# A change to a kernel

A Trainium2 kernel in raw Bass. Each change is traced through the code before it is run; then its result is given, and at the end why.

## The inputs

From the reference program:

~~~python
kernel_name = 'mk_decoder_postln_d1_seqx_r2_4d4750'
~~~

The reference program's inputs, by name, type and shape:

~~~text
x: float32 [16, 256, 512]
ctx_1024: float32 [16, 256, 512]
mask_BxSxS2_ik1: int32 [16, 256, 256]
L0_attn_Wq: float32 [1024, 512]
L0_attn_bq: float32 [1024]
L0_attn_Wk: float32 [1024, 512]
L0_attn_bk: float32 [1024]
L0_attn_Wv: float32 [1024, 512]
L0_attn_bv: float32 [1024]
L0_attn_Wo: float32 [512, 1024]
L0_attn_bo: float32 [512]
L0_xattn_Wv: float32 [512, 64]
L0_xattn_Wk: float32 [512, 64]
L0_xattn_Wq: float32 [512, 64]
L0_xattn_Wo: float32 [64, 512]
L0_xattn_bo: float32 [512]
L0_ffn_gate_weight: float32 [32, 512]
L0_ffn_gate_up_proj: float32 [32, 768, 512]
L0_ffn_down_proj: float32 [32, 512, 384]
~~~

## The kernel

This version passes the check below. Parts that the changes do not touch are left out, as marked.

~~~python
import concourse.bass as bass
from concourse import mybir
from contextlib import ExitStack
import math
F32 = mybir.dt.float32
F16 = mybir.dt.float16
I32 = mybir.dt.int32
ALU = mybir.AluOpType
ACT = mybir.ActivationFunctionType
AX = mybir.AxisListType
P = 128
B, S, D = 16, 256, 512
N = B * S
H, DK = 16, 64
E = H * DK
DC = D // P
EC = E // P
TT = S // P
NX, TOP, CAP, F = 32, 8, 512, 384
FC = F // P
CC = CAP // P
XD = 64
WGU = DC * 2 * F
WDN = FC * D
EPS = 1e-5
LOG_P_SCALE = math.log(4096.0)
SCORE = 1.0 / 8.0
W_SCALE = 256.0
P_SCALE = 4096.0
HV = DK + 1
PT = 4
PARTS = ((0, 0), (0, 1), (1, 0))
LOW, HIGH = 32, CAP // 32
QUARTERS = P // LOW
ROUND = 1.5 * 2 ** 28
HALF_CODE = N // 2
def count(b, per, c=0):
    return b * per + c
def past(eng, sem, value):
    if isinstance(value, int) and value <= 0:
        return
    eng.wait_ge(sem, value)
def wait_apart(eng, sem, value, held, times):
    if not isinstance(value, int):
        value = eng.snap(eng.to_reg(value))
    eng.wait_ge(held, times)
    past(eng, sem, value)
def waits_apart(eng, held, times, *waits):
    waits = [(sem, value if isinstance(value, int) else eng.snap(eng.to_reg(value))) for sem, value in waits]
    for sem, value in waits:
        eng.wait_ge(held, times)
        past(eng, sem, value)
def build(nc, xT, x_rows, ctxT, mask, wqT, wkT, wvT, woT, bq, bk, bv, bo,
          x_wv, x_wk, x_wq, x_wo, x_bo, gateT, wguT, wdnT, out):
    ctx = ExitStack()
    with ctx:
        def sb(name, shape, dt=F32):
            return ctx.enter_context(nc.sbuf_tensor(name, shape, dt))
        def sem(name):
            return ctx.enter_context(nc.semaphore(name))
        x2_rows = nc.dram_tensor("x2_rows", [N, D + NX], F32, kind="Internal").ap()
        acc_rows = nc.dram_tensor("acc_rows", [N + CAP, D], F32, kind="Internal").ap()
        XQ, XK, XV = slice(0, XD), slice(XD, 3 * XD), slice(3 * XD, 4 * XD)
        XG = slice(4 * XD, 4 * XD + NX)
        arena_wo = sb("arena_wo", [P, 3 * 2 * DC * E + 2 * EC * D], F16)
        arena_w = arena_wo[:, 0:3 * 2 * DC * E]
        arena_o = arena_wo[:, 3 * 2 * DC * E:]
        wqkv = arena_w[:, :].rearrange("p (w s c n) -> p w s c n", w=3, s=2, c=DC)
        wo = arena_o[:, :].rearrange("p (s c n) -> p s c n", s=2, c=EC)
        wx = sb("wx", [P, 2, DC, 4 * XD + NX], F16)
        wxo = sb("wxo", [P, 2, D], F16)
# ... lines 72 to 75 left out
        ident = sb("ident", [P, P])
        before = sb("before", [P, P], F16)
        ones = sb("ones", [P, P], F16)
        count_i = sb("count_i", [P, LOW + HIGH + TT], I32)
        token = sb("token", [P, TT])
        code = sb("code", [P, TT])
        low_no = sb("low_no", [P, LOW], F16)
        high_no = sb("high_no", [P, HIGH], F16)
# ... lines 84 to 106 left out
        xr, z, x1, x2 = (arena_r[:, k] for k in range(4))
        x2_parts = x1[:, :, :].rearrange("p t n -> p (t n)").bitcast(F16).rearrange("p (t s n) -> p t s n", t=TT, s=2)
        before_f32 = z[:, 0, 0:P]
        stats1 = sb("stats1", [P, TT, 6])
        mv1 = sb("mv1", [P, TT, 2])
        ve1 = sb("ve1", [P, TT])
        rstd1 = sb("rstd1", [P, TT])
        stats2 = sb("stats2", [P, TT, 6])
        mv2 = sb("mv2", [P, TT, 2])
        ve2 = sb("ve2", [P, TT])
# ... lines 117 to 121 left out
        x1T = sb("x1T", [P, 2, DC, S], F16)
        q2 = sb("q2", [P, 2, S], F16)
        k2 = sb("k2", [P, 2, S], F16)
        v2 = sb("v2", [P, 2, TT, XD], F16)
        p2 = sb("p2", [P, TT, S])
# ... lines 127 to 129 left out
        rden2 = sb("rden2", [P, TT])
        p2T = sb("p2T", [P, 2, 2, S], F16)
        o2 = sb("o2", [P, 2, S], F16)
        x2T = stage[:, 1, 1024:2048].bitcast(F16).rearrange("p (t m n) -> p t m n", t=TT, m=2 * DC)
        top_l = sb("top_l", [P, TT, 8])
        neg_l = sb("neg_l", [P, TT])
        ex = sb("ex", [P, TT, NX])
# ... lines 137 to 141 left out
        sel = sb("sel", [P, TT, NX], F16)
        sel_sum = sb("sel_sum", [P, 2, NX], F16)
# ... lines 144 to 146 left out
        place32 = sb("place32", [P, TT * NX])
        low_neg = sb("low_neg", [P, TT * NX], F16)
        high_one = sb("high_one", [P, TT * NX], F16)
        hots = stage[:, 1, 2048:4096].bitcast(F16)
        hot_low = hots[:, 0:TT * NX * LOW].rearrange("p (n a) -> p n a", a=LOW)
        hot_high = hots[:, TT * NX * LOW:TT * NX * (LOW + HIGH)].rearrange("p (n a) -> p n a", a=HIGH)
        slots = sb("slots", [P, NX, HIGH])
# ... lines 154 to 166 left out
                                         .rearrange("p (g t) -> p g t", g=GROUPS) for k in range(8, 12))
        NW = WGU + WDN
# ... lines 169 to 174 stand in the diff
        xg_parts = arena_p[:, :].bitcast(F16).rearrange("p (b c n) -> p b c n", b=2, c=CC)[:, :, :, 0:2 * D]
        xgT = [a[:, 0:2 * DC * CAP].rearrange("p (m n) -> p m n", m=2 * DC) for a in (arena_v, arena_x)]
# ... lines 177 to 179 left out
        bank = [ctx.enter_context(nc.psum_tensor(f"bank{i}", [P, 512], F32)) for i in range(8)]
        ps_qk = bank[0]
        ps_v = bank[1]
        ps_s = (bank[2:4], bank[4:6])
        ps_o = bank[6][:, 0:4 * HV].rearrange("p (g d) -> p g d", g=4)
        ps_x = bank[7]
        ps_gate = bank[7][:, 0:TT * NX].rearrange("p (t e) -> p t e", t=TT)
        ps_pos = bank[7][:, 0:TT * NX]
# ... lines 188 to 198 stand in the diff
        ld_w = [sem("ld_w0"), sem("ld_w1")]
        ld_setup = [sem(f"ld_setup{k}") for k in range(6)]
# ... lines 201 to 205 left out
        qk_mm, qk_hi, qk_lo = sem("qk_mm"), sem("qk_hi"), sem("qk_lo")
        s_mm, s_maxd, s_negd = sem("s_mm"), sem("s_maxd"), sem("s_negd")
        e_done, p_hi, p_lo = sem("e_done"), sem("p_hi"), sem("p_lo")
        p_turned = [sem(f"p_turned{k}") for k in range(PT)]
        v_mm, v_hi, v_lo = sem("v_mm"), sem("v_hi"), sem("v_lo")
        pv_mm, o_rden, o_done = sem("pv_mm"), sem("o_rden"), sem("o_done")
        o_hi, o_lo, o_turned = sem("o_hi"), sem("o_lo"), sem("o_turned")
        bv_hi, bv_lo, bv_mm, bo_done = sem("bv_hi"), sem("bv_lo"), sem("bv_mm"), sem("bo_done")
        wo_mm, xb_done = sem("wo_mm"), sem("xb_done")
        ln1, ln1_rstd, x1_done, x1b_done = sem("ln1"), sem("ln1_rstd"), sem("x1_done"), sem("x1b_done")
        x1t_mm, x1t_hi, x1t_lo = sem("x1t_mm"), sem("x1t_hi"), sem("x1t_lo")
        ct_hi, ct_lo = sem("ct_hi"), sem("ct_lo")
        kv_mm, kv_hi, kv_lo = sem("kv_mm"), sem("kv_hi"), sem("kv_lo")
        q2_mm, q2_hi, q2_lo = sem("q2_mm"), sem("q2_hi"), sem("q2_lo")
        s2_mm, mask_done, s2_dve = sem("s2_mm"), sem("mask_done"), sem("s2_dve")
        e2_done, r2_done, p2_done = sem("e2_done"), sem("r2_done"), sem("p2_done")
        t2_mm, t2_hi, t2_lo = sem("t2_mm"), sem("t2_hi"), sem("t2_lo")
        pv2_mm, o2_hi, o2_lo = sem("pv2_mm"), sem("o2_hi"), sem("o2_lo")
        out2_mm = sem("out2_mm")
        ln2, ln2_rstd, x2_done = sem("ln2"), sem("ln2_rstd"), sem("x2_done")
# ... lines 226 to 231 stand in the diff
        table = sem("table")
        from_done, cur_done = sem("from_done"), sem("cur_done")
# ... lines 234 to 236 left out
        ew_hi, ew_lo_gu, ew_lo_dn = sem("ew_hi"), sem("ew_lo_gu"), sem("ew_lo_dn")
# ... lines 238 to 249 left out
        N_CONST, N_CONSTV = 12, 7
        Q0, K0, V0, Q1, K1, V1, Q2, K2, O0, O1, X3, XO = range(12)
        SETUP = 12
        EH, EQ = E // 2, E // 4
        PIECES = {Q0: (0, 0, EQ), Q1: (0, EQ, EQ), Q2: (0, EH, EH), K0: (1, 0, EQ), K1: (1, EQ, EQ), K2: (1, EH, EH),
# ... lines 255 to 283 left out
        def rounds_apart(ramp, work, drain):
            ramp()
# ... lines 286 to 292 stand in the diff
            return ap[bass.ds(b * S, S), :].rearrange("(t p) n -> p t n", p=P)
        block = ctx.enter_context(nc.Block())
        @block.sync
        def _(sp):
# ... lines 297 to 299 left out
            def columns(n):
                w, at, width = PIECES[n]
# ... lines 302 to 332 left out
            def load_expert(e, place):
                sp.dma_start(stage[:, place, 0:WGU].rearrange("p (c f) -> p c f", c=DC),
                             wguT[e].rearrange("(c p) f -> p c f", p=P)).then_inc(ld_w[place], 16)
                sp.dma_start(stage[:, place, WGU:NW].rearrange("p (c n) -> p c n", c=FC),
                             wdnT[e].rearrange("(c p) n -> p c n", p=P)).then_inc(ld_w[place], 16)
# ... lines 338 to 375 left out
            def turn_x2(u):
                past(sp, gate_mm, u)
                sp.wait_ge(parts_hi, count(u, 1, 1))
                sp.wait_ge(parts_lo, count(u, 1, 1))
                for k in range(TT):
                    sp.dma_start_transpose(x2T[:, k], x2_parts[:, k].rearrange("p s n -> p (s n)")).then_inc(x2_turned, 16)
            def store_parts(u):
                sp.wait_ge(parts_lo, count(u, 1, 1))
                sp.dma_start(rows_of(x2_rows[:, 0:D], u), x1[:, :, :]).then_inc(st_parts, 16)
            def load_first():
                sp.wait_ge(pv_mm, B * EC)
# ... lines 387 to 395 stand in the diff
                turn_probs(0, 1)
# ... lines 397 to 480 left out
            def drain():
# ... lines 482 to 491 left out
                turn_x2(B - 2)
# ... lines 493 to 499 stand in the diff
                store_weights(B - 1)
            rounds_apart(ramp, work, drain)
            def turn_tokens(e, k, landed):
                used = count(e, FC, -FC)
# ... lines 504 to 511 left out
            def turn_first():
# ... lines 513 to 519 stand in the diff
            def next_but_one(e, place):
                sp.wait_ge(ew_lo_gu, count(e, 1, 1))
                sp.wait_ge(ew_lo_dn, count(e, 1, 1))
                load_expert(e + 2, place)
# ... lines 524 to 544 left out
        def _(pe):
            def split_mm(out_ap, lhs, rhs, chunks):
                for n, (a, c) in enumerate(PARTS):
                    for i in range(chunks):
                        mm = pe.matmul(out_ap, lhs(a, i), rhs(c, i),
                                       start=(n == 0 and i == 0), stop=(n == 2 and i == chunks - 1))
                return mm
            def half_mm(bank, lhs, rhs, chunks):
                per = chunks // 2
                for n, (a, c) in enumerate(PARTS):
                    for i in range(per):
                        for h in range(2):
                            mm = pe.matmul(bank[h * XD:(h + 1) * XD, 0:S], lhs(a, h * per + i), rhs(c, h * per + i),
                                           start=(n == 0 and i == 0), stop=(n == 2 and i == per - 1),
                                           skip_group_check=True)
                return mm
# ... lines 561 to 615 left out
            def project(b, t, head):
                if t == 0:
                    pe.wait_ge(o_turned, count(b, EC // 2 * 16, EC // 2 * 16))
                    if head:
                        pe.wait_ge(v_lo, count(b + 1, 4, 4))
                    else:
                        pe.wait_ge(x1t_lo, count(b - 1, TT, 1))
                else:
                    pe.wait_ge(ln1, count(b, 7, t))
                split_mm(ps_v[:, :], lambda a, i: oT[:, i // 2, 4 * (i % 2) + 2 * a + t, :],
# ... lines 626 to 639 stand in the diff
                pe.wait_ge(ln1, count(b, 7, TT))
                if isinstance(b, int) and b == 0:
                    pe.wait_ge(w_split_lo, SETUP)
                split_mm(ps_v[:, 0:S], lambda a, i: wx[:, a, i, XK],
                         lambda c, i: ct[:, c, i, :], DC)
                for t in range(TT):
                    mm = split_mm(ps_v[:, S + t * XD:S + (t + 1) * XD],
                                  lambda a, i: ct[:, a, i, t * P:(t + 1) * P], lambda c, i: wx[:, c, i, XV], DC)
# ... lines 648 to 697 stand in the diff
                pe.wait_ge(rt, count(b, RT, CODED))
                if route:
                    pe.wait_ge(ln2, count(b + 1, 7, TT))
                for e in range(NX):
                    for t in range(TT):
# ... lines 703 to 708 stand in the diff
                              start=True, stop=True).then_inc(warm, 1)
            def free_scores():
                pe.wait_ge(e_done, 2 * B * EC)
# ... lines 712 to 891 left out
            def drain():
# ... lines 893 to 906 left out
                keep_warm(WARM_ROUTE[0])
                cross_weigh(B - 2)
# ... lines 909 to 935 stand in the diff
            pe.wait_ge(warm, WARM_START)
            rounds(pe, ramp, work, drain)
            def up_gate(e, k, turned):
                pe.wait_ge(xg_turned[k], turned)
                pe.wait_ge(ew_lo_gu, count(e, 1, 1))
# ... lines 941 to 981 left out
        def _(act):
# ... lines 983 to 1020 left out
            def values_hi(b, g):
# ... lines 1022 to 1025 left out
                nc.scalar.activation(v[:, 0, t, half * H // 2:(half + 1) * H // 2, 0:DK],
                                     ps_v[:, :].rearrange("p (h d) -> p h d", d=DK), ACT.Copy,
                                     scale=1.0 / W_SCALE).then_inc(v_hi, 1)
            def split_bv():
                act.wait_ge(ld_bias, 48)
                nc.scalar.activation(bv_parts[:, 0, :], bqkv[:, 2, :], ACT.Copy, scale=W_SCALE).then_inc(bv_hi, 1)
            def x1_hi(b, t):
# ... lines 1033 to 1039 stand in the diff
                nc.scalar.activation(ct[:, 0, :, :], ct32[:, :, :], ACT.Copy).then_inc(ct_hi, 1)
            def kv2_hi(b):
                act.wait_ge(kv_mm, count(b, 1, 1))
                past(act, pv2_mm, count(b, 1))
                nc.scalar.activation(k2[:, 0, :], ps_v[:, 0:S], ACT.Copy, scale=1.0 / W_SCALE).then_inc(kv_hi, 1)
                nc.scalar.activation(v2[:, 0].rearrange("p t n -> p (t n)"), ps_v[:, S:S + TT * XD], ACT.Copy,
                                     scale=1.0 / W_SCALE).then_inc(kv_hi, 1)
# ... lines 1047 to 1053 stand in the diff
                    ins = nc.scalar.activation(p2[:, t, :], p2[:, t, :], ACT.Exp, bias=n2[:, t:t + 1],
                                               accum_out=den2[:, t:t + 1])
                ins.then_inc(e2_done, 1)
# ... lines 1057 to 1068 stand in the diff
            def weights_hi(e, k, part, place, loads):
                if part == GU:
# ... lines 1071 to 1083 stand in the diff
                act.wait_ge(qk_mm, B * EC)
                act.wait_ge(v_mm, B * 4)
# ... lines 1086 to 1268 left out
            def drain():
# ... lines 1270 to 1282 left out
                o2_high(B - 2)
                parts_high(B - 2)
# ... lines 1285 to 1299 stand in the diff
            def expert(e, k, ahead, loads):
                if ahead:
                    weights_hi(e + 1, 1 - k, GU, k, loads)
                for f in range(FC):
# ... lines 1304 to 1330 left out
        def _(dve):
            vec = nc.vector
            def low(dst, src, hi, scale=1.0):
                return vec.scalar_tensor_tensor(out=dst, in0=src, scalar=scale, in1=hi, op0=ALU.mult, op1=ALU.subtract)
# ... lines 1335 to 1381 left out
            def residual1(b, t):
                dve.wait_ge(wo_mm, count(b, TT, t + 1))
                if t == 0:
                    dve.wait_ge(xb_done, count(b, 1, 1))
                    past(dve, x1b_done, count(b, 1))
                    past(dve, ln2, count(b, 7))
                vec.scalar_tensor_tensor(out=z[:, t, :], in0=ps_v[:, :], scalar=1.0 / W_SCALE, in1=xr[:, t, :],
                                         op0=ALU.mult, op1=ALU.add).then_inc(ln1, 1)
            def moments(b, rows, stats, mv, ve, ln, before_it):
                for t in range(TT):
                    dve.wait_ge(ln, count(b, 7, t + 1))
                    vec.bn_stats(stats[:, t, :], rows[:, t, :]).then_inc(ln, 1)
                for t in range(TT):
                    wait_apart(dve, ln, count(b, 7, TT + t + 1), s_constv, N_CONSTV)
                    vec.bn_aggr(mv[:, t, :], stats[:, t, :]).then_inc(ln, 1)
                past(dve, before_it, count(b, 1))
                dve.wait_ge(ln, count(b, 7, 6))
                vec.tensor_scalar(ve[:, :], mv[:, :, 1], EPS, None, ALU.add).then_inc(ln, 1)
            def norm1(b):
                for t in range(TT):
                    if t == 0:
                        dve.wait_ge(ln1_rstd, count(b, 1, 1))
                        past(dve, st_parts, count(b, 16))
                        past(dve, x2_turned, count(b, TT * 16))
                    vec.scalar_tensor_tensor(out=x1[:, t, :], in0=z[:, t, :], scalar=mv1[:, t, 0:1],
                                             in1=rstd1[:, t:t + 1].to_broadcast([P, D]),
# ... lines 1408 to 1414 stand in the diff
                low(ct[:, 1, :, :], ct32[:, :, :], ct[:, 0, :, :]).then_inc(ct_lo, 1)
            def kv2_lo(b):
                dve.wait_ge(kv_hi, count(b, 2, 2))
                low(k2[:, 1, :], ps_v[:, 0:S], k2[:, 0, :], 1.0 / W_SCALE).then_inc(kv_lo, 1)
                low(v2[:, 1].rearrange("p t n -> p (t n)"), ps_v[:, S:S + TT * XD],
# ... lines 1420 to 1431 stand in the diff
                dve.wait_ge(s2_dve, count(b, 3, 2))
                vec.tensor_scalar(n2[:, :], m2[:, :], -1.0, None, ALU.mult).then_inc(s2_dve, 1)
# ... lines 1434 to 1451 stand in the diff
                    if t == 0:
                        dve.wait_ge(ln2_rstd, count(b, 1, 1))
                        past(dve, st_x2, count(b, 16))
                        past(dve, parts_lo, count(b, 1))
                    vec.tensor_scalar(x2[:, t, :], x1[:, t, :], mv2[:, t, 0:1], rstd2[:, t:t + 1],
                                      ALU.subtract, ALU.mult).then_inc(x2_done, 1)
            def step(b, n):
                past(dve, rt, count(b, RT, n))
            def parts_low(b):
                dve.wait_ge(parts_hi, count(b, 1, 1))
                vec.tensor_tensor(x2_parts[:, :, 1, :], x2[:, :, :], x2_parts[:, :, 0, :], ALU.subtract).then_inc(parts_lo, 1)
# ... lines 1463 to 1469 stand in the diff
                by_row = lambda ap: ap.unsqueeze(2).to_broadcast([P, TT, NX])
                dve.wait_ge(rt_exp, count(b, 1, 1))
                vec.reciprocal(rden_l[:, :], den_l[:, :]).then_inc(rt, 1)
                step(b, 4)
                vec.tensor_tensor(pr[:, :, :], ex[:, :, :], by_row(rden_l[:, :]), ALU.mult).then_inc(rt, 1)
# ... lines 1475 to 1485 left out
            def share(b):
# ... lines 1487 to 1489 left out
                vec.reciprocal(w_rsum[:, :], w_sum[:, :]).then_inc(rt, 1)
                step(b, 13)
                past(dve, st_w, count(b, 16))
                vec.scalar_tensor_tensor(out=w32[:, :, :], in0=pr[:, :, :], scalar=1.0 / W_SCALE, in1=by_row(w_rsum[:, :]),
# ... lines 1494 to 1505 stand in the diff
            def tell_low(b):
                step(b, 18)
                past(dve, slot_mm, count(b, 1))
                vec.tensor_tensor(hot_low[:, :, :], low_no[:, :].unsqueeze(1).to_broadcast([P, TT * NX, LOW]),
                                  low_neg[:, :].unsqueeze(2).to_broadcast([P, TT * NX, LOW]), ALU.is_equal).then_inc(rt, 1)
            def tell_high(b):
                vec.tensor_tensor(hot_high[:, :, :], high_no[:, :].unsqueeze(1).to_broadcast([P, TT * NX, HIGH]),
                                  high_one[:, :].unsqueeze(2).to_broadcast([P, TT * NX, HIGH]), ALU.is_equal).then_inc(rt, 1)
                vec.tensor_scalar(code[:, :], token[:, :], float(HALF_CODE), -2.0 * HALF_CODE - 1.0, ALU.is_gt, ALU.mult)\
                   .then_inc(rt, 1)
                step(b, 21)
                vec.tensor_tensor(code[:, :], code[:, :], token[:, :], ALU.add).then_inc(rt, 1)
                step(b, 22)
                for t in range(TT):
                    at = slice(t * NX, (t + 1) * NX)
                    vec.tensor_scalar(hot_high[:, at, :], hot_high[:, at, :], code[:, t:t + 1], None, ALU.mult).then_inc(rt, 1)
                vec.tensor_scalar(token[:, :], token[:, :], float(TT * P), None, ALU.add).then_inc(rt, 1)
            def add_slots(b):
                dve.wait_ge(slot_mm, count(b, 1, 1))
                if isinstance(b, int) and b == 0:
# ... lines 1526 to 1531 stand in the diff
                dve.wait_ge(slot_done, B)
                for q in range(QUARTERS):
                    vec.tensor_copy(slot_code[q * LOW:(q + 1) * LOW, at, :],
# ... lines 1535 to 1547 left out
                vec.tensor_copy(idx_from[:, at, :], tok0[:, at, :]).then_inc(table, 1)
                vec.tensor_tensor(idx_to[:, at, :], tok0[:, at, :], tok[:, at, :], ALU.add).then_inc(table, 1)
            def weights_lo(e, k, part, place, n, done):
                dve.wait_ge(ew_hi, count(e, 2, n))
# ... lines 1552 to 1557 stand in the diff
                weights_lo(e, k, slice(WGU, NW), place, 2, ew_lo_dn)
# ... lines 1559 to 1740 left out
            def drain():
# ... lines 1742 to 1754 left out
                q2_low(B - 2)
                heads_out(B - 1, 5)
                masked(B - 2)
# ... lines 1758 to 1811 stand in the diff
                if ahead:
                    gate_up_lo(e + 1, 1 - k, k)
                for f in range(FC):
# ... lines 1815 to 1847 left out
        def _(pool):
# ... lines 1849 to 1902 left out
            def normalise2(b):
                pool.wait_ge(r2_done, count(b, 1, 1))
                gp.tensor_tensor(p2[:, :, :], p2[:, :, :], rden2[:, :].unsqueeze(2).to_broadcast([P, TT, S]), ALU.mult)\
                  .then_inc(p2_done, 1)
# ... lines 1907 to 2029 left out
            def drain():
# ... lines 2031 to 2039 left out
                mask_rows(B - 1)
# ... lines 2041 to 2047 stand in the diff
            def column(dst, k, src, e, done):
# ... lines 2049 to 2114 left out
    rows = lambda m: a(m).reshape(N, -1)
# ... lines 2116 to 2131 left out
~~~

## The check

Each version is built for the chip and then run in the instruction-level simulator with its race detector on. The run must end, and the outputs must be finite and agree with the reference within bounds. A version can fail by a data race, a semaphore race, a deadlock, NaN or inf, wrong values, a read of memory that it has not written, or a refusal by the build. The simulator fills memory that was never written with NaN and refuses most reads of bytes that still belong to an earlier tile.

## Change 1, to the kernel above

~~~diff
--- before.py
+++ after.py
@@ -169,6 +169,8 @@
         ew = arena_w[:, 0:4 * NW].rearrange("p (b s n) -> p b s n", b=2, s=2)
         ew_gu = ew[:, :, :, 0:WGU].rearrange("p b s (c f) -> p b s c f", c=DC)
         ew_dn = ew[:, :, :, WGU:NW].rearrange("p b s (c n) -> p b s c n", c=FC)
+        second_gu = arena_o[:, 0:2 * WGU].bitcast(F32)
+        second_dn = arena_w[:, 4 * NW + 2 * FC * CAP:4 * NW + 2 * FC * CAP + 2 * WDN].bitcast(F32)
         hT = arena_w[:, 4 * NW:4 * NW + 2 * FC * CAP].rearrange("p (s f n) -> p s f n", s=2, f=FC)
         y = arena_o[:, :].bitcast(F32).rearrange("p (b c n) -> p b c n", b=2, c=CC)
         xg = arena_p[:, :].rearrange("p (b c n) -> p b c n", b=2, c=CC)
@@ -188,11 +190,15 @@
         ps_slot = bank[7][0:LOW, :].rearrange("p (e h) -> p e h", e=NX)
         ps_h = (bank[0:2], bank[2:4])
         ps_y = bank[4:8]
+        ps_x1_last, ps_x2_last = (bank[4], bank[5]), (bank[2], bank[4])
+        ps_x_last = bank[6]
+        ps_gate_last = ps_x_last[:, 0:TT * NX].rearrange("p (t e) -> p t e", t=TT)
+        ps_slot_last = bank[0][0:LOW, :].rearrange("p (e h) -> p e h", e=NX)
         FIRST = (slice(0, 2), slice(2, NX))
         ps_warm = bank[3]
         WARM_START = 16
-        WARM_ROUTE = (10, 12, 16)
-        WARM = (16, 16)
+        WARM_ROUTE = (10, 12)
+        WARM = (10, 14)
         WARM_FIRST = 24
         s_const = sem("s_const")
         s_constv = sem("s_constv")
@@ -226,6 +232,8 @@
         st_x2 = sem("st_x2")
         parts_hi, parts_lo, st_parts, x2_turned = sem("parts_hi"), sem("parts_lo"), sem("st_parts"), sem("x2_turned")
         gate_mm, rt_exp, rt = sem("gate_mm"), sem("rt_exp"), sem("rt")
+        x2t_mm, x2t_hi, x2t_lo = sem("x2t_mm"), sem("x2t_hi"), sem("x2t_lo")
+        told, slot_last = sem("told"), sem("slot_last")
         pos_mm, slot_mm, slot_done = sem("pos_mm"), sem("slot_mm"), sem("slot_done")
         st_w = sem("st_w")
         warm = sem("warm")
@@ -286,7 +294,14 @@
             for r in range(4, B):
                 work(r)
             drain()
-        x1_bank = (ps_v, ps_x)
+        def last(b):
+            return isinstance(b, int) and b == B - 1
+        def x1_bank(b, t):
+            return (ps_x1_last if last(b) else (ps_v, ps_x))[t]
+        def cross_bank(b):
+            return ps_x_last if last(b) else ps_x
+        def gate_bank(b):
+            return ps_gate_last if last(b) else ps_gate
         def cols(r):
             return bass.ds(r * S, S)
         def rows_of(ap, b):
@@ -387,9 +402,11 @@
                 sp.wait_ge(o_turned, B * EC // 2 * 16)
                 load_expert(0, 0)
             def load_second():
-                sp.wait_ge(ew_lo_gu, 1)
-                sp.wait_ge(ew_lo_dn, 1)
-                load_expert(1, 0)
+                sp.wait_ge(wo_mm, B * TT)
+                sp.dma_start(second_gu.rearrange("p (c f) -> p c f", c=DC),
+                             wguT[1].rearrange("(c p) f -> p c f", p=P)).then_inc(ld_w[0], 16)
+                sp.dma_start(second_dn.rearrange("p (c n) -> p c n", c=FC),
+                             wdnT[1].rearrange("(c p) n -> p c n", p=P)).then_inc(ld_w[0], 16)
             def ramp():
                 turn_probs(0, 0)
                 cross_pieces()
@@ -493,7 +510,6 @@
                 store_parts(B - 2)
                 store_x2(B - 2)
                 load_second()
-                turn_x2(B - 1)
                 store_weights(B - 2)
                 store_x2(B - 1)
                 store_parts(B - 1)
@@ -513,7 +529,8 @@
                 for c in range(CC):
                     sp.wait_ge(ld_first[c], 16)
                     sp.dma_start_transpose(xgT[0][:, :, c * P:(c + 1) * P], xg_parts[:, 0, c, :]).then_inc(xg_turned[0], 16)
-            sp.wait_ge(slot_mm, B)
+            sp.wait_ge(slot_mm, B - 1)
+            sp.wait_ge(slot_last, 1)
             turn_first()
             load_expert(2, 1)
             turn_tokens(1, 1, 64)
@@ -626,14 +643,16 @@
                          lambda c, i: wo[:, c, i, :], EC).then_inc(wo_mm, 1)
             def turn_x1(b, t, fill):
                 pe.wait_ge(x1_done, count(b, TT, t + 1))
-                if t == 0:
+                if last(b):
+                    pe.wait_ge(e_done, 2 * B * EC)
+                elif t == 0:
                     pe.wait_ge(kv_lo, count(b, 2, 2))
                 elif fill:
                     pe.wait_ge(rt_exp, count(b - 1, 1, 1))
                 else:
                     pe.wait_ge(bo_done, 1)
                 for c in range(DC):
-                    mm = pe.transpose(x1_bank[t][:, c * P:(c + 1) * P], x1[:, t, c * P:(c + 1) * P], ident[:, :])
+                    mm = pe.transpose(x1_bank(b, t)[:, c * P:(c + 1) * P], x1[:, t, c * P:(c + 1) * P], ident[:, :])
                 mm.then_inc(x1t_mm, 1)
             def ctx_kv(b):
                 pe.wait_ge(ct_lo, count(b, 1, 1))
@@ -648,50 +667,64 @@
                 mm.then_inc(kv_mm, 1)
             def cross_q(b, fill):
                 pe.wait_ge(x1t_lo, count(b, TT, TT))
-                if fill:
+                if last(b):
+                    pe.wait_ge(o_done, B * EC)
+                elif fill:
                     pe.wait_ge(rt, count(b - 1, RT, POS_READ))
-                half_mm(ps_x, lambda a, i: wx[:, a, i, XQ], lambda c, i: x1T[:, c, i, :], DC).then_inc(q2_mm, 1)
+                half_mm(cross_bank(b), lambda a, i: wx[:, a, i, XQ], lambda c, i: x1T[:, c, i, :], DC).then_inc(q2_mm, 1)
             def cross_scores(b):
                 pe.wait_ge(q2_lo, count(b, 1, 1))
                 pe.wait_ge(kv_lo, count(b, 2, 1))
                 pe.wait_ge(s_const, N_CONST)
                 for t in range(TT):
-                    mm = split_mm(ps_x[:, t * S:(t + 1) * S], lambda a, i: q2[:, a, t * P:(t + 1) * P],
+                    mm = split_mm(cross_bank(b)[:, t * S:(t + 1) * S], lambda a, i: q2[:, a, t * P:(t + 1) * P],
                                   lambda c, i: k2[:, c, :], 1)
                 mm.then_inc(s2_mm, 1)
             def cross_turn(b):
                 pe.wait_ge(p2_done, count(b, 1, 1))
                 for c in range(2):
                     for t in range(TT):
-                        mm = pe.transpose(ps_x[:, c * S + t * P:c * S + (t + 1) * P],
+                        mm = pe.transpose(cross_bank(b)[:, c * S + t * P:c * S + (t + 1) * P],
                                           p2[:, t, c * P:(c + 1) * P], ident[:, :])
                 mm.then_inc(t2_mm, 1)
             def cross_weigh(b):
                 pe.wait_ge(t2_lo, count(b, 1, 1))
-                half_mm(ps_x, lambda a, i: v2[:, a, i, :], lambda c, i: p2T[:, c, i, :], 2).then_inc(pv2_mm, 1)
+                half_mm(cross_bank(b), lambda a, i: v2[:, a, i, :], lambda c, i: p2T[:, c, i, :], 2).then_inc(pv2_mm, 1)
             def cross_project(b, t):
                 if t == 0:
                     pe.wait_ge(o2_lo, count(b, 1, 1))
                 else:
                     pe.wait_ge(ln2, count(b, 7, t))
                 pe.wait_ge(s_const, N_CONST)
-                split_mm(ps_x[:, :], lambda a, i: o2[:, a, t * P:(t + 1) * P], lambda c, i: wxo[:, c, :], 1)\
+                split_mm(cross_bank(b)[:, :], lambda a, i: o2[:, a, t * P:(t + 1) * P], lambda c, i: wxo[:, c, :], 1)\
                     .then_inc(out2_mm, 1)
+            def turn_last(t):
+                pe.wait_ge(x2_done, count(B - 1, TT, t + 1))
+                pe.wait_ge(x1t_lo, B * TT)
+                for c in range(DC):
+                    mm = pe.transpose(ps_x2_last[t][:, c * P:(c + 1) * P], x2[:, t, c * P:(c + 1) * P], ident[:, :])
+                mm.then_inc(x2t_mm, 1)
             def gate(b, fill):
-                if fill:
-                    pe.wait_ge(slot_done, count(b - 1, 1, 1))
-                pe.wait_ge(x2_turned, count(b, TT * 16, TT * 16))
+                if last(b):
+                    pe.wait_ge(ln2, count(b, 7, TT))
+                else:
+                    if fill:
+                        pe.wait_ge(slot_done, count(b - 1, 1, 1))
+                    pe.wait_ge(x2_turned, count(b, TT * 16, TT * 16))
                 for t in range(TT):
-                    mm = split_mm(ps_gate[:, t, :], lambda a, i: x2T[:, t, a * DC + i, :],
+                    if last(b):
+                        pe.wait_ge(x2t_lo, t + 1)
+                    mm = split_mm(gate_bank(b)[:, t, :], lambda a, i: x2T[:, t, a * DC + i, :],
                                   lambda c, i: wx[:, c, i, XG], DC)
                 mm.then_inc(gate_mm, 1)
             def positions(b, route):
                 if route:
                     pe.wait_ge(x1t_lo, count(b + 1, TT, TT))
                 pe.wait_ge(rt, count(b, RT, 11))
+                place = ps_x_last if last(b) else ps_pos
                 for t in range(TT):
-                    pe.matmul(ps_pos[:, t * NX:(t + 1) * NX], before[:, :], sel[:, t, :], start=True, stop=False)
-                    mm = pe.matmul(ps_pos[:, t * NX:(t + 1) * NX], ones[:, :], sel_sum[:, t, :],
+                    pe.matmul(place[:, t * NX:(t + 1) * NX], before[:, :], sel[:, t, :], start=True, stop=False)
+                    mm = pe.matmul(place[:, t * NX:(t + 1) * NX], ones[:, :], sel_sum[:, t, :],
                                    start=False, stop=True)
                 mm.then_inc(pos_mm, 1)
             def fill_slots(b, route):
@@ -703,6 +736,14 @@
                         mm = pe.matmul(ps_slot[:, e, :], hot_low[:, t * NX + e, :], hot_high[:, t * NX + e, :],
                                        start=(t == 0), stop=(t == TT - 1))
                 mm.then_inc(slot_mm, 1)
+            def fill_last():
+                pe.wait_ge(qk_hi, B * EC)
+                for t in range(TT):
+                    pe.wait_ge(told, (5, 8)[t])
+                    for e in range(NX):
+                        mm = pe.matmul(ps_slot_last[:, e, :], hot_low[:, t * NX + e, :], hot_high[:, t * NX + e, :],
+                                       start=(t == 0 and e == 0), stop=(t == TT - 1 and e == NX - 1), skip_group_check=True)
+                mm.then_inc(slot_last, 1)
             def keep_warm(times):
                 for _ in range(times):
                     pe.matmul(ps_warm[:, :], ones[:, :], ones[:, :].unsqueeze(1).to_broadcast([P, 4, P]),
@@ -909,27 +950,28 @@
                 cross_project(B - 2, 0)
                 cross_project(B - 2, 1)
                 project(B - 1, 0, False)
+                project(B - 1, 1, False)
                 fill_slots(B - 3, True)
-                project(B - 1, 1, False)
                 ctx_kv(B - 1)
-                gate(B - 2, True)
-                keep_warm(WARM_ROUTE[1])
                 turn_x1(B - 1, 0, True)
                 turn_x1(B - 1, 1, True)
+                gate(B - 2, True)
+                cross_q(B - 1, True)
                 positions(B - 2, True)
-                cross_q(B - 1, True)
                 cross_scores(B - 1)
-                keep_warm(WARM_ROUTE[2])
+                keep_warm(WARM_ROUTE[1])
                 cross_turn(B - 1)
                 cross_weigh(B - 1)
                 cross_project(B - 1, 0)
                 cross_project(B - 1, 1)
+                keep_warm(WARM[0])
+                turn_last(0)
+                turn_last(1)
+                gate(B - 1, True)
                 fill_slots(B - 2, True)
-                keep_warm(WARM[0])
-                gate(B - 1, True)
                 positions(B - 1, False)
                 keep_warm(WARM[1])
-                fill_slots(B - 1, False)
+                fill_last()
                 keep_warm(WARM_FIRST)
             pe.wait_ge(s_const, N_CONST)
             keep_warm(WARM_START)
@@ -1033,7 +1075,7 @@
                 act.wait_ge(x1t_mm, count(b, TT, t + 1))
                 past(act, q2_mm, count(b, 1))
                 nc.scalar.activation(x1T[:, 0, :, t * P:(t + 1) * P],
-                                     x1_bank[t][:, :].rearrange("p (c n) -> p c n", c=DC), ACT.Copy).then_inc(x1t_hi, 1)
+                                     x1_bank(b, t)[:, :].rearrange("p (c n) -> p c n", c=DC), ACT.Copy).then_inc(x1t_hi, 1)
             def split_ctx(b):
                 act.wait_ge(ld_ctx, count(b, 16, 16))
                 past(act, kv_mm, count(b, 1))
@@ -1047,7 +1089,7 @@
             def q2_high(b):
                 act.wait_ge(q2_mm, count(b, 1, 1))
                 past(act, s2_mm, count(b, 1))
-                nc.scalar.activation(q2[:, 0, :], ps_x[:, 0:S], ACT.Copy, scale=1.0 / W_SCALE).then_inc(q2_hi, 1)
+                nc.scalar.activation(q2[:, 0, :], cross_bank(b)[:, 0:S], ACT.Copy, scale=1.0 / W_SCALE).then_inc(q2_hi, 1)
             def exp2(b):
                 act.wait_ge(s2_dve, count(b, 3, 3))
                 for t in range(TT):
@@ -1057,12 +1099,12 @@
             def turned2_hi(b):
                 act.wait_ge(t2_mm, count(b, 1, 1))
                 past(act, pv2_mm, count(b, 1))
-                nc.scalar.activation(p2T[:, 0].rearrange("p c n -> p (c n)"), ps_x[:, :], ACT.Copy,
+                nc.scalar.activation(p2T[:, 0].rearrange("p c n -> p (c n)"), cross_bank(b)[:, :], ACT.Copy,
                                      scale=P_SCALE).then_inc(t2_hi, 1)
             def o2_high(b):
                 act.wait_ge(pv2_mm, count(b, 1, 1))
                 past(act, out2_mm, count(b, TT))
-                nc.scalar.activation(o2[:, 0, :], ps_x[:, 0:S], ACT.Copy, scale=1.0 / P_SCALE).then_inc(o2_hi, 1)
+                nc.scalar.activation(o2[:, 0, :], cross_bank(b)[:, 0:S], ACT.Copy, scale=1.0 / P_SCALE).then_inc(o2_hi, 1)
             W0 = 32 + 48
             W1 = 48
             GU, DN = slice(0, WGU), slice(WGU, NW)
@@ -1071,13 +1113,22 @@
                     act.wait_ge(ld_w[place], loads)
                     past(act, y_mm, count(e, CC, -CC))
                 nc.scalar.activation(ew[:, k, 0, part], stage[:, place, part], ACT.Copy, scale=W_SCALE).then_inc(ew_hi, 1)
+            def second_hi():
+                act.wait_ge(ld_w[0], 64)
+                nc.scalar.activation(ew[:, 1, 0, GU], second_gu, ACT.Copy, scale=W_SCALE).then_inc(ew_hi, 1)
+                nc.scalar.activation(ew[:, 1, 0, DN], second_dn, ACT.Copy, scale=W_SCALE).then_inc(ew_hi, 1)
+            def x2_high(t):
+                act.wait_ge(x2t_mm, t + 1)
+                act.wait_ge(gate_mm, B - 1)
+                nc.scalar.activation(x2T[:, t, 0:DC, :], ps_x2_last[t][:, :].rearrange("p (c n) -> p c n", c=DC),
+                                     ACT.Copy).then_inc(x2t_hi, 1)
             def parts_high(b):
                 act.wait_ge(x2_done, count(b, TT, TT))
                 nc.scalar.activation(x2_parts[:, :, 0, :], x2[:, :, :], ACT.Copy).then_inc(parts_hi, 1)
             def gate_exp(b):
                 act.wait_ge(rt, count(b, RT, 3))
                 for t in range(TT):
-                    ins = nc.scalar.activation(ex[:, t, :], ps_gate[:, t, :], ACT.Exp, bias=neg_l[:, t:t + 1], scale=1.0 / W_SCALE,
+                    ins = nc.scalar.activation(ex[:, t, :], gate_bank(b)[:, t, :], ACT.Exp, bias=neg_l[:, t:t + 1], scale=1.0 / W_SCALE,
                                                accum_out=den_l[:, t:t + 1])
                 ins.then_inc(rt_exp, 1)
             def free_weights():
@@ -1285,15 +1336,16 @@
                 weights_hi(0, 0, GU, 0, 32)
                 weights_hi(0, 0, DN, 0, 32)
                 kv2_hi(B - 1)
-                gate_exp(B - 2)
                 x1_hi(B - 1, 0)
                 x1_hi(B - 1, 1)
+                gate_exp(B - 2)
                 q2_high(B - 1)
                 exp2(B - 1)
                 turned2_hi(B - 1)
                 o2_high(B - 1)
-                weights_hi(1, 1, GU, 0, 64)
-                weights_hi(1, 1, DN, 0, 64)
+                second_hi()
+                x2_high(0)
+                x2_high(1)
                 parts_high(B - 1)
                 gate_exp(B - 1)
             rounds(act, ramp, work, drain)
@@ -1408,7 +1460,7 @@
                                              op0=ALU.subtract, op1=ALU.mult).then_inc(x1_done, 1)
             def x1_lo(b, t):
                 dve.wait_ge(x1t_hi, count(b, TT, t + 1))
-                low(x1T[:, 1, :, t * P:(t + 1) * P], x1_bank[t][:, :].rearrange("p (c n) -> p c n", c=DC),
+                low(x1T[:, 1, :, t * P:(t + 1) * P], x1_bank(b, t)[:, :].rearrange("p (c n) -> p c n", c=DC),
                     x1T[:, 0, :, t * P:(t + 1) * P]).then_inc(x1t_lo, 1)
             def split_ctx(b):
                 dve.wait_ge(ct_hi, count(b, 1, 1))
@@ -1420,12 +1472,12 @@
                     v2[:, 0].rearrange("p t n -> p (t n)"), 1.0 / W_SCALE).then_inc(kv_lo, 1)
             def q2_low(b):
                 dve.wait_ge(q2_hi, count(b, 1, 1))
-                low(q2[:, 1, :], ps_x[:, 0:S], q2[:, 0, :], 1.0 / W_SCALE).then_inc(q2_lo, 1)
+                low(q2[:, 1, :], cross_bank(b)[:, 0:S], q2[:, 0, :], 1.0 / W_SCALE).then_inc(q2_lo, 1)
             def masked(b):
                 dve.wait_ge(s2_mm, count(b, 1, 1))
                 dve.wait_ge(mask_done, count(b, 1, 1))
                 past(dve, t2_mm, count(b, 1))
-                vec.scalar_tensor_tensor(out=p2[:, :, :], in0=ps_x[:, :].rearrange("p (t k) -> p t k", t=TT), scalar=SCORE,
+                vec.scalar_tensor_tensor(out=p2[:, :, :], in0=cross_bank(b)[:, :].rearrange("p (t k) -> p t k", t=TT), scalar=SCORE,
                                          in1=mask_add[:, :, :], op0=ALU.mult, op1=ALU.add).then_inc(s2_dve, 1)
                 dve.wait_ge(s2_dve, count(b, 3, 1))
                 vec.tensor_reduce(m2[:, :], p2[:, :, :], AX.X, ALU.max).then_inc(s2_dve, 1)
@@ -1434,18 +1486,23 @@
             def row_scales2(b):
                 dve.wait_ge(e2_done, count(b, 1, 1))
                 vec.reciprocal(rden2[:, :], den2[:, :]).then_inc(r2_done, 1)
+            def normalise_last():
+                row_scales2(B - 1)
+                dve.wait_ge(r2_done, B)
+                vec.tensor_tensor(p2[:, :, :], p2[:, :, :], rden2[:, :].unsqueeze(2).to_broadcast([P, TT, S]), ALU.mult)\
+                   .then_inc(p2_done, 1)
             def turned2_lo(b):
                 dve.wait_ge(t2_hi, count(b, 1, 1))
-                low(p2T[:, 1].rearrange("p c n -> p (c n)"), ps_x[:, :], p2T[:, 0].rearrange("p c n -> p (c n)"),
+                low(p2T[:, 1].rearrange("p c n -> p (c n)"), cross_bank(b)[:, :], p2T[:, 0].rearrange("p c n -> p (c n)"),
                     P_SCALE).then_inc(t2_lo, 1)
             def o2_low(b):
                 dve.wait_ge(o2_hi, count(b, 1, 1))
-                low(o2[:, 1, :], ps_x[:, 0:S], o2[:, 0, :], 1.0 / P_SCALE).then_inc(o2_lo, 1)
+                low(o2[:, 1, :], cross_bank(b)[:, 0:S], o2[:, 0, :], 1.0 / P_SCALE).then_inc(o2_lo, 1)
             def residual2(b, t):
                 dve.wait_ge(out2_mm, count(b, TT, t + 1))
                 if t == 0:
                     dve.wait_ge(x1b_done, count(b, 1, 1))
-                vec.scalar_tensor_tensor(out=x1[:, t, :], in0=ps_x[:, :], scalar=1.0 / W_SCALE, in1=z[:, t, :],
+                vec.scalar_tensor_tensor(out=x1[:, t, :], in0=cross_bank(b)[:, :], scalar=1.0 / W_SCALE, in1=z[:, t, :],
                                          op0=ALU.mult, op1=ALU.add).then_inc(ln2, 1)
             def norm2(b):
                 for t in range(TT):
@@ -1463,7 +1520,7 @@
             def gate_max(b):
                 wait_apart(dve, gate_mm, count(b, 1, 1), s_constv, N_CONSTV)
                 for t in range(TT):
-                    vec.max(top_l[:, t, :], ps_gate[:, t, :]).then_inc(rt, 1)
+                    vec.max(top_l[:, t, :], gate_bank(b)[:, t, :]).then_inc(rt, 1)
                 step(b, 2)
                 vec.tensor_scalar(neg_l[:, :], top_l[:, :, 0], -1.0 / W_SCALE, None, ALU.mult).then_inc(rt, 1)
             def choose(b):
@@ -1494,12 +1551,13 @@
                                          op0=ALU.mult, op1=ALU.mult).then_inc(rt, 1)
             def places(b):
                 flat = lambda ap: ap.rearrange("p t e -> p (t e)")
+                pos = ps_x_last[:, 0:TT * NX] if last(b) else ps_pos
                 dve.wait_ge(pos_mm, count(b, 1, 1))
                 vec.scalar_tensor_tensor(out=sel_sum[:, 0, :], in0=left[:, 1, :], scalar=-1.0, in1=sel_sum[:, 1, :],
                                          op0=ALU.is_equal, op1=ALU.add).then_inc(rt, 1)
-                vec.tensor_scalar(place32[:, :], ps_pos[:, :], 0.5 - LOW / 2, ROUND, ALU.add, ALU.add).then_inc(rt, 1)
+                vec.tensor_scalar(place32[:, :], pos[:, :], 0.5 - LOW / 2, ROUND, ALU.add, ALU.add).then_inc(rt, 1)
                 step(b, 16)
-                vec.scalar_tensor_tensor(out=low_neg[:, :], in0=place32[:, :], scalar=-ROUND, in1=ps_pos[:, :],
+                vec.scalar_tensor_tensor(out=low_neg[:, :], in0=place32[:, :], scalar=-ROUND, in1=pos[:, :],
                                          op0=ALU.add, op1=ALU.subtract).then_inc(rt, 1)
                 vec.scalar_tensor_tensor(out=high_one[:, :], in0=place32[:, :], scalar=LOW - ROUND, in1=flat(sel[:, :, :]),
                                          op0=ALU.add, op1=ALU.mult).then_inc(rt, 1)
@@ -1526,6 +1584,68 @@
                     dve.wait_ge(st_zero, 16)
                 past(dve, slot_done, count(b, 1))
                 vec.tensor_tensor(slots[0:LOW, :, :], slots[0:LOW, :, :], ps_slot[:, :, :], ALU.add).then_inc(slot_done, 1)
+            def low_part(b, t):
+                at = slice(t * NX, (t + 1) * NX)
+                if t == 0:
+                    step(b, 18)
+                    past(dve, slot_mm, count(b, 1))
+                return vec.tensor_tensor(hot_low[:, at, :], low_no[:, :].unsqueeze(1).to_broadcast([P, NX, LOW]),
+                                         low_neg[:, at].unsqueeze(2).to_broadcast([P, NX, LOW]), ALU.is_equal)
+            def high_part(at, width):
+                return vec.tensor_tensor(hot_high[:, at, :], high_no[:, :].unsqueeze(1).to_broadcast([P, width, HIGH]),
+                                         high_one[:, at].unsqueeze(2).to_broadcast([P, width, HIGH]), ALU.is_equal)
+            def code_sign():
+                return vec.tensor_scalar(code[:, :], token[:, :], float(HALF_CODE), -2.0 * HALF_CODE - 1.0, ALU.is_gt, ALU.mult)
+            def code_sum():
+                return vec.tensor_tensor(code[:, :], code[:, :], token[:, :], ALU.add)
+            def coded(t):
+                at = slice(t * NX, (t + 1) * NX)
+                return vec.tensor_scalar(hot_high[:, at, :], hot_high[:, at, :], code[:, t:t + 1], None, ALU.mult)
+            def tell_high_only(b):
+                high_part(slice(0, TT * NX), TT * NX).then_inc(rt, 1)
+                code_sign().then_inc(rt, 1)
+                step(b, 21)
+                code_sum().then_inc(rt, 1)
+            def tell_code(b, t):
+                step(b, 22)
+                coded(t).then_inc(rt, 1)
+                if t == TT - 1:
+                    vec.tensor_scalar(token[:, :], token[:, :], float(TT * P), None, ALU.add).then_inc(rt, 1)
+            def code_last():
+                step(B - 2, 25)
+                code_sign().then_inc(told, 1)
+                dve.wait_ge(told, 1)
+                code_sum().then_inc(told, 1)
+            def tell_last(t):
+                at = slice(t * NX, (t + 1) * NX)
+                low_part(B - 1, t).then_inc(told, 1)
+                high_part(at, NX).then_inc(told, 1)
+                dve.wait_ge(told, (4, 7)[t])
+                coded(t).then_inc(told, 1)
+            def parts_half(t):
+                if t == 0:
+                    dve.wait_ge(parts_hi, B)
+                return vec.tensor_tensor(x2_parts[:, t, 1, :], x2[:, t, :], x2_parts[:, t, 0, :], ALU.subtract)
+            def x2_low(t):
+                dve.wait_ge(x2t_hi, t + 1)
+                low(x2T[:, t, DC:2 * DC, :], ps_x2_last[t][:, :].rearrange("p (c n) -> p c n", c=DC),
+                    x2T[:, t, 0:DC, :]).then_inc(x2t_lo, 1)
+            def stats_first(rows, stats, ln):
+                dve.wait_ge(ln, count(B - 1, 7, 1))
+                vec.bn_stats(stats[:, 0, :], rows[:, 0, :])
+            def moments_rest(rows, stats, mv, ve, ln, before_it):
+                dve.wait_ge(ln, count(B - 1, 7, 2))
+                vec.bn_stats(stats[:, 1, :], rows[:, 1, :]).then_inc(ln, 2)
+                wait_apart(dve, ln, count(B - 1, 7, 4), s_constv, N_CONSTV)
+                for t in range(TT):
+                    vec.bn_aggr(mv[:, t, :], stats[:, t, :]).then_inc(ln, 1)
+                past(dve, before_it, B - 1)
+                dve.wait_ge(ln, count(B - 1, 7, 6))
+                vec.tensor_scalar(ve[:, :], mv[:, :, 1], EPS, None, ALU.add).then_inc(ln, 1)
+            def add_last():
+                dve.wait_ge(slot_last, 1)
+                dve.wait_ge(slot_done, B - 1)
+                vec.tensor_tensor(slots[0:LOW, :, :], slots[0:LOW, :, :], ps_slot_last[:, :, :], ALU.add).then_inc(slot_done, 1)
             def tables(k):
                 at = FIRST[k]
                 width = at.stop - at.start
@@ -1552,6 +1672,10 @@
                 if n == 1:
                     past(dve, y_mm, count(e, CC, -CC))
                 low(ew[:, k, 1, part], stage[:, place, part], ew[:, k, 0, part], W_SCALE).then_inc(done, 1)
+            def second_lo():
+                dve.wait_ge(ew_hi, 4)
+                low(ew[:, 1, 1, 0:WGU], second_gu, ew[:, 1, 0, 0:WGU], W_SCALE).then_inc(ew_lo_gu, 1)
+                low(ew[:, 1, 1, WGU:NW], second_dn, ew[:, 1, 0, WGU:NW], W_SCALE).then_inc(ew_lo_dn, 1)
             def gate_up_lo(e, k, place):
                 weights_lo(e, k, slice(0, WGU), place, 1, ew_lo_gu)
             def down_lo(e, k, place):
@@ -1758,54 +1882,62 @@
                 row_scales2(B - 2)
                 heads_out(B - 1, 6)
                 heads_out(B - 1, 7)
+                split_ctx(B - 1)
                 turned2_lo(B - 2)
                 o2_low(B - 2)
                 residual2(B - 2, 0)
                 residual2(B - 2, 1)
                 moments(B - 2, x1, stats2, mv2, ve2, ln2, ln2_rstd)
                 tell_low(B - 3)
-                tell_high(B - 3)
                 residual1(B - 1, 0)
                 norm2(B - 2)
+                stats_first(z, stats1, ln1)
+                tell_high(B - 3)
+                parts_low(B - 2)
+                residual1(B - 1, 1)
+                moments_rest(z, stats1, mv1, ve1, ln1, ln1_rstd)
                 add_slots(B - 3)
-                parts_low(B - 2)
-                split_ctx(B - 1)
-                gate_up_lo(0, 0, 0)
-                residual1(B - 1, 1)
-                moments(B - 1, z, stats1, mv1, ve1, ln1, ln1_rstd)
-                gate_max(B - 2)
                 kv2_lo(B - 1)
                 norm1(B - 1)
+                x1_lo(B - 1, 0)
+                gate_max(B - 2)
+                x1_lo(B - 1, 1)
                 choose(B - 2)
-                x1_lo(B - 1, 0)
-                x1_lo(B - 1, 1)
+                q2_low(B - 1)
                 share(B - 2)
                 places(B - 2)
-                down_lo(0, 0, 0)
-                q2_low(B - 1)
                 masked(B - 1)
-                tell_low(B - 2)
-                row_scales2(B - 1)
+                low_part(B - 2, 0)
+                normalise_last()
+                low_part(B - 2, 1).then_inc(rt, 1)
                 turned2_lo(B - 1)
+                tell_high_only(B - 2)
                 o2_low(B - 1)
+                tell_code(B - 2, 0)
                 residual2(B - 1, 0)
-                tell_high(B - 2)
+                stats_first(x1, stats2, ln2)
+                tell_code(B - 2, 1)
                 residual2(B - 1, 1)
-                moments(B - 1, x1, stats2, mv2, ve2, ln2, ln2_rstd)
-                add_slots(B - 2)
+                moments_rest(x1, stats2, mv2, ve2, ln2, ln2_rstd)
                 norm2(B - 1)
-                parts_low(B - 1)
+                code_last()
+                x2_low(0)
+                x2_low(1)
                 gate_max(B - 1)
+                parts_half(0)
                 choose(B - 1)
                 share(B - 1)
                 places(B - 1)
-                tell_low(B - 1)
-                tell_high(B - 1)
-                add_slots(B - 1)
+                tell_last(0)
+                tell_last(1)
+                add_slots(B - 2)
+                parts_half(1).then_inc(parts_lo, 1)
+                add_last()
                 tables(0)
                 tables(1)
-                gate_up_lo(1, 1, 0)
-                down_lo(1, 1, 0)
+                gate_up_lo(0, 0, 0)
+                down_lo(0, 0, 0)
+                second_lo()
             dve.wait_ge(s_constv, N_CONSTV)
             rounds(dve, ramp, work, drain)
             def expert(e, k, ahead):
@@ -2041,7 +2173,6 @@
                 add_bias(B - 1)
                 rstd(B - 2, ln2, rstd2, ve2, ln2_rstd, x2_done)
                 rstd(B - 1, ln1, rstd1, ve1, ln1_rstd, x1_done)
-                normalise2(B - 1)
                 add_bias2(B - 1)
                 rstd(B - 1, ln2, rstd2, ve2, ln2_rstd, x2_done)
             rounds(pool, ramp, work, drain)
~~~

### Trace

1. The hunks in diff order.
- Views: `second_gu` on `arena_o`, `second_dn` on the tail of `arena_w`.
- PSUM: last-batch views on banks 4/5 (x1), 2/4 (x2), 6 (cross, gate, positions), 0 (slots). Warm counts change.
- Semaphores: `x2t_mm/hi/lo`, `told`, `slot_last`. Helpers: `last`, `x1_bank`, `cross_bank`, `gate_bank`.
- SP: `load_second` waits `wo_mm` and uses the new views, still on `ld_w[0]`. `turn_x2(B-1)` is removed. The final wait is split into `slot_mm` B-1 and `slot_last` 1.
- PE: last-batch waits and banks, `turn_last`, `fill_last`, new drain order.
- ACT: `second_hi`, `x2_high`, `gate_exp(B-2)` moved.
- DVE: split tell/parts/moments helpers, `add_last`, `second_lo`, and weight splits of expert 0 moved to the end. It also takes `normalise_last` from Pool.

2. Sizes. WGU = 4·2·384 = 3072, WDN = 1536, NW = 4608. `second_gu` takes 6144 of `arena_o`'s 8192 F16. `second_dn` runs from 18432+3072 = 21504 to 24576, exactly the end of `arena_w`. It lies above hT (18432..21504) and outside `ew` (0..18432). Both views fit.

3. Are the old contents dead? `wo` is last read by `project(B-1, 1)`, whose `wo_mm` reaches B·TT = 32, the value SP awaits. `wqkv` is read by earlier matmuls, and the Trainium skill's PSUM page says that matmuls complete in program order. Closed.

4. `ld_w[0]` counts. `load_expert(0, 0)` adds 32, and the second load adds another 32. ACT has `weights_hi(0, 0, GU, 0, 32)`, a wait for 32, and later `act.wait_ge(ld_w[0], 64)`. At 64 all four DMAs have landed. Is 32 reachable only by expert 0's two DMAs? Before the change, `load_second` waited `ew_lo_gu` ≥ 1, which follows `ew_hi` ≥ 1, which follows ACT's wait for 32. The new line waits only `wo_mm` ≥ 32.

5. Does another chain restore that order? SP's steps before it are `turn_x2(B-2)`, `store_parts(B-2)` and `store_x2(B-2)`. The first two need `parts_hi`/`parts_lo` at B-1. ACT's `parts_high(B-2)` stands immediately before `weights_hi(0, 0, GU, 0, 32)`, so it proves nothing about that later wait. `store_x2`'s body is left out; its evident input, `x2_done(B-2)`, comes from DVE `norm2(B-2)`.

DVE has moved `gate_up_lo(0, 0, 0)` to the end of the drain, so nothing DVE does by then needs `ew_hi`. `split_ctx(B-1)` needs `ct_hi`, produced by ACT before the printed tail. PE's `project(B-1, 1)` needs `ln1` 7(B-1)+1, from `residual1(B-1, 0)`, which needs no weight split either. No printed edge leads from expert 0's landed loads to the second DMAs.

6. Consequence. Four DMAs can be in flight on one semaphore: for example 15+15 increments from expert 0's pair and two from the second pair make 32. The Trainium skill's DMA page states that two DMAs in flight sharing a semaphore can satisfy a wait before the first has landed, and that completion is not FIFO per issuing engine. ACT would then read `stage[:, 0, ...]` before one of its shares lands. The time between `load_first` and `load_second` makes this unlikely, but nothing orders it.

7. x1 and cross banks. `turn_x1` on 4/5 waits `e_done` 2·B·EC = 256, so score exponentials have finished. Bank 6 waits `o_done` B·EC. Its cross uses chain through `q2_lo`, `t2_lo`, `o2_lo` and `ln2`. Gate waits `ln2` TT, and positions wait `rt` 11, after `rt_exp`. Closed.

8. x2 transpose. Bank 2 holds old scores, while warm matmuls use bank 3. Bank 4's x1 reads close with `x1t_lo` B·TT. `x2_high` awaits `gate_mm` B-1 before replacing `x2T`. `x2_low` follows `x2t_hi`, and gate follows `x2t_lo`. All transposed bytes are written before gate reads them.

9. `fill_last`: one `start=True` clears bank 0's quadrant 0. Each of the other e columns then finds its bit clear at t=0 and overwrites; t=1 accumulates. That matches the Trainium skill's PSUM rule on `first_mm`. `told` is 2 after the code, 3,4,5 for t=0 and 6,7,8 for t=1; PE awaits 5 and 8. Correct.

10. `rt` for B-2: the low pair gives 19, high 20, sign 21, sum 22, coded 23 and 24, token 25. `code_last` waits 25. The first low half has no increment, but its successor's increment covers it in DVE's FIFO.

11. Moments: residuals give 1 and 2, the second `bn_stats` adds 2 making 4, aggregates 5 and 6, ve 7. The skill's overview says compute semaphores increment by 1, so `.then_inc(ln, 2)` might be refused. Its SWDGE/HWDGE excess remarks concern DMAs and do not settle it. This stays a smaller risk.

12. Deadlock walk. PE `turn_x1` → ACT `x1_hi` → DVE `x1_lo(0)`. `gate(B-2)` follows both turns, so `gate_max` is fed without `x1_lo(1)`. `cross_q` follows `x1_lo(1)`, and `positions(B-2)` follows it without needing `q2_lo`. `places` then frees DVE for `masked`. `fill_slots(B-2)` is issued before `positions(B-1)`, so `low_part(B-1, 0)` gets `slot_mm` B-1. `add_last` needs `slot_done` B-1 from `add_slots(B-2)`. No cycle.

13. Pool loses `normalise2(B-1)`, and DVE supplies both `r2_done` and `p2_done` once. `parts_half(1)` carries the single `parts_lo` for B-1. SP's B-1 store and ACT's and DVE's writes stay ordered by it.

14. Reuse by y: `y` overlays `second_gu`. hT's remaining halves come from DVE after `second_lo` if the expert body keeps its evident order; those lines are left out. No finding is taken there.

15. Weighing. Arithmetic, banks and the new handshakes hold. The fault found is the lost order before the second pair of `ld_w[0]` increments, leaving ACT's wait for 32 open to them. A semaphore-race report is the leading forecast. The increment of 2 ranks below it. A pass remains quite possible if the detector takes one queue's DMAs as ordered.

Verdict before the run: it fails with a semaphore race (chance of passing: 45 in 100).

### Result

The version failed with a semaphore race.

~~~text
SemaphoreRace: SP (I-1198) increments semaphore 102:ld_w0 from 32 to 48 and is not ordered after Activation (I-7744)'s wait for it >= 32, which can be met by SP (I-1186) (incremented it to 16), SP (I-1187) (incremented it to 32) and also by SP (I-1187) (incremented it to 32) and this update: on hardware the wait may pass after either.
~~~

## Trying a fix

Steps 4 to 6 found this. SP's I-1198, raising `ld_w0` from 32 to 48, is the second expert's first DMA; I-1186 and I-1187 are expert 0's, and Activation's I-7744 is `weights_hi(0, 0, GU, 0, 32)`. SP must see 32 before issuing the second pair.

~~~diff
--- before.py
+++ after.py
@@ -403,4 +403,5 @@
                 load_expert(0, 0)
             def load_second():
+                sp.wait_ge(ld_w[0], 32)
                 sp.wait_ge(wo_mm, B * TT)
                 sp.dma_start(second_gu.rearrange("p (c f) -> p c f", c=DC),
~~~

With both increments of expert 0 seen by SP, the later pair is ordered after everything that Activation's wait for 32 counted. The wait for 64 still counts all four DMAs. No deadlock arises, since `load_first` has already issued the awaited pair. Buffers and totals stay the same. The remaining risk is a second fault behind this one, in the `ln` increment of 2 or in reuse by left-out expert code; a pass is more likely. Chance of passing: 77 in 100.

The patched version passed the check.

The run confirms that SP's wait for 32 on `ld_w[0]` is enough for the check; the patched version was not run on a chip. The patch cures the fault and gives up only an overlap: the second pair cannot be in flight beside expert 0's. "SP must see 32" is too strong, since a semaphore of its own for the second pair would also do. That `load_first` comes earlier rests on left-out drain lines, though the message's order agrees.

## Why change 1 failed

The message reports a breach of this rule: for a wait for at least a count, a later increment is safe when it is ordered after the wait or after the increments that the wait counted, and here it was ordered after neither. Before the change, the waits for `ew_lo_gu` and `ew_lo_dn` gave the first order, through ACT's own split. By the DMA rule that step 6 cites, the fault is real on a chip: ACT could convert stale bytes of `stage[:, 0]`.

The trace in hindsight. The forecast was right. Step 4 found the lost waits, step 5 searched for another chain, and the arithmetic of step 6 recounts. Step 5 rested partly on left-out lines: the body of `store_x2` and where ACT increments `ct_hi`; the message bears out that no such edge exists. Step 14 left the expert body open. The patched version keeps `.then_inc(ln, 2)`, so its pass settles step 11's doubt for the build and the simulator. It also clears, for the simulator, the bank reuse and the handshakes of steps 7 to 13, and the deadlock walk.

To carry over. When a change replaces the wait before a DMA that shares a semaphore with an earlier DMA, check that the new wait still follows the consumer's wait for the earlier count, or the increments which that wait counts, besides freeing the destination bytes.
